# A change to a kernel

A Trainium2 kernel in Tile for eight cores. Each change is traced through the code before it is run; then its result is given, and at the end why.

## The inputs

From the reference program:

~~~python
kernel_name = 'mk_adaln_d2_jaxref_r8_0ebbdf'
~~~

The reference program's inputs, by name, type and shape, before any split over the cores:

~~~text
L0_attn_x: bfloat16 [8, 512, 128]
L0_attn_w_qkv: bfloat16 [384, 128]
L0_attn_w_out: bfloat16 [128, 128]
L0_attn_b_out: bfloat16 [128]
L0_ffn_gate_w: bfloat16 [8, 128]
L0_ffn_w1: bfloat16 [8, 128, 352]
L0_ffn_w2: bfloat16 [8, 352, 128]
L0_ffn_w3: bfloat16 [8, 128, 352]
L0_ffn_sw1: bfloat16 [128, 192]
L0_ffn_sw2: bfloat16 [192, 128]
L0_ffn_sw3: bfloat16 [128, 192]
L0_c: bfloat16 [8, 128]
L0_wmod: bfloat16 [128, 768]
L1_attn_wq_lat: bfloat16 [128, 32]
L1_attn_wk_lat: bfloat16 [128, 32]
L1_attn_wv_lat: bfloat16 [128, 32]
L1_attn_wq_heads: bfloat16 [32, 128]
L1_attn_wk_heads: bfloat16 [32, 128]
L1_attn_wv_heads: bfloat16 [32, 128]
L1_attn_w_proj: bfloat16 [128, 128]
L1_attn_b_proj: bfloat16 [128]
L1_ffn_Wr: bfloat16 [128, 8]
L1_ffn_W1: bfloat16 [8, 128, 128]
L1_ffn_W2: bfloat16 [8, 128, 128]
L1_c: bfloat16 [8, 128]
L1_wmod: bfloat16 [128, 768]
~~~

## The kernel

This version passes the check below. Parts that the changes do not touch are left out, as marked.

~~~python
import concourse.bass as bass
import concourse.tile as tile
from concourse import mybir
BF = mybir.dt.bfloat16
F32 = mybir.dt.float32
FR = mybir.dt.float32r
U32 = mybir.dt.uint32
I32 = mybir.dt.int32
AF = mybir.ActivationFunctionType
ALU = mybir.AluOpType
AX = mybir.AxisListType
ENG = mybir.EngineType
EPS = 1e-5
LMIN, LMAX = 1e-30, 1e30
def input_shard_spec():
    ax = ("core_a", "core_b", "hbm")
    return {
        "L0_attn_x": (ax, None, None),
        "L0_c": (ax, None),
        "L1_c": (ax, None),
    }
def kernel(tc: tile.TileContext, ins: dict, outs: list) -> None:
    nc = tc.nc
    out = outs[0]
    clock = {"V": 0.0, "S": 0.0, "P": 0.0, "G": 0.0}
    state = {"rec": None, "pe": 1.2, "act": None}
    def cost(e, name, args, kw):
        o = kw.get("out", args[0])
        n = 1
        for d in o.shape[1:]:
            n *= d
        if e == "P":
            src = kw.get("rhs", args[2]) if name == "matmul" else args[1]
            c = n / state["pe"] * (4 if src.dtype == F32 else 1)
            return c / 2 if name == "matmul" and src.shape[0] == 32 else max(c, 27)
        if e == "S":
            f = args[2] if name == "activation" else AF.Copy
            load = 0
            if f in (AF.Silu, AF.Exp, AF.Ln) and (f == AF.Silu) != state["act"]:
                state["act"], load = f == AF.Silu, 1283
            return load + 55 + 0.833 * n
        ins_ = [a for a in list(args[1:]) + list(kw.values()) if hasattr(a, "dtype") and hasattr(a, "shape")]
        if e == "G":
            if kw.get("op") == ALU.pow:
                return 320 + 165 * n
            return 60 + n * (2.1 if name == "tensor_tensor" else 1.1)
        psum = any("PSUM" in str(a.space) for a in ins_)
        if psum or name in ("bn_stats", "scalar_tensor_tensor", "select") or any(a.dtype in (F32, FR) and len(ins_) > 1 for a in ins_):
            return 65 + 1.04 * n + (60 if n < 64 else 0)
        return 125 if n < 64 else 70 + 0.53 * n
    class Eng:
        def __init__(self, key, eng):
            self.key, self.eng = key, eng
        def __getattr__(self, name):
            f = getattr(self.eng, name)
            def call(*args, **kw):
                if state["rec"] is not None:
                    state["rec"].append((self.key, name, f, args, kw))
                    return None
                return f(*args, **kw)
            return call
    V, S, P, G = Eng("V", nc.vector), Eng("S", nc.scalar), Eng("P", nc.tensor), Eng("G", nc.gpsimd)
    with (
        tc.sbuf_pool(name="w", bufs=1) as wp,
        tc.sbuf_pool(name="a", bufs=2) as ap_,
        tc.psum_pool(name="ps", bufs=2) as pp,
        nc.allow_low_precision("bf16 matmul operands"),
        nc.allow_non_contiguous_dma("small parameter loads"),
    ):
        made = {}
        def W(name, shape, dt=BF):
            if name not in made:
                made[name] = wp.tile(shape, dt, name=name)
            return made[name]
        def T(name, shape, dt=BF, bufs=2):
            return ap_.tile(shape, dt, name=name, tag=name, bufs=bufs)
        def PS(name="m", shape=(128, 512), dt=F32):
            return pp.tile(list(shape), dt, name=name, tag=name, bufs={"m": 4, "s": 2}[name])
        want = {"m": 0, "s": 0}
        left = {"m": 4, "s": 2}
        avail = {"m": [0.0] * 4, "s": [0.0] * 2}
        def big():
            want["s"] += 1
            return PS("s", (128, 1024))
        def free(tag, n=1):
            if state["rec"] is not None:
                state["rec"].append(("free", tag, None, (n,), {}))
            else:
                left[tag] += n
        x0 = W("x0", [128, 4, 128])
        wqkv = W("wqkv", [128, 3, 128])
        cc = W("cc", [128, 2])
        wmod = [W(f"wmod{i}", [128, 768]) for i in range(2)]
        xin = ins["L0_attn_x"][0].rearrange("(t p) d -> p t d", p=128)
        S.preload_act_table_set("natural_log_exp_and_others")
        nc.sync.dma_start(out=x0[:, 0:2], in_=xin[:, 0:2])
        nc.sync.dma_start(out=cc[:, 0:1], in_=ins["L0_c"].rearrange("o d -> d o"))
        nc.sync.dma_start(out=wqkv[:], in_=ins["L0_attn_w_qkv"].rearrange("(t p) d -> p t d", p=128))
        nc.sync.dma_start(out=wmod[0][:], in_=ins["L0_wmod"][:, :])
        nc.sync.dma_start(out=x0[:, 2:4], in_=xin[:, 2:4])
        nc.sync.dma_start(out=cc[:, 1:2], in_=ins["L1_c"].rearrange("o d -> d o"))
        nc.sync.dma_start(out=wmod[1][:], in_=ins["L1_wmod"][:, :])
        wout = W("wout", [128, 128])
        nc.sync.dma_start(out=wout[:], in_=ins["L0_attn_w_out"][:, :])
        brow = W("brow", [1, 2, 128])
        nc.sync.dma_start(out=brow[:, 0, :], in_=ins["L0_attn_b_out"].rearrange("(o d) -> o d", o=1))
        nc.sync.dma_start(out=brow[:, 1, :], in_=ins["L1_attn_b_proj"].rearrange("(o d) -> o d", o=1))
        gw = W("gw", [8, 128])
        nc.sync.dma_start(out=gw[:], in_=ins["L0_ffn_gate_w"][:, :])
        sw1 = W("sw1", [128, 256])
        sw3 = W("sw3", [128, 256])
        sw2 = W("sw2", [128, 2, 128])
        w1 = W("w1", [128, 8, 352])
        w3 = W("w3", [128, 8, 352])
        w2a = W("w2a", [128, 16, 128])
        w2b = W("w2b", [96, 8, 128])
        fw1 = W("fw1", [128, 8, 128])
        fw2 = W("fw2", [128, 8, 128])
        w2v = ins["L0_ffn_w2"]
        nc.sync.dma_start(out=sw2[:, 0, :], in_=ins["L0_ffn_sw2"][0:128, :])
        nc.sync.dma_start(out=sw2[0:64, 1, :], in_=ins["L0_ffn_sw2"][128:192, :])
        for c in range(2):
            nc.sync.dma_start(out=w2a[:, c * 8:c * 8 + 8, :],
                              in_=w2v[:, c * 128:c * 128 + 128, :].rearrange("e p d -> p e d"))
        nc.sync.dma_start(out=w2b[:], in_=w2v[:, 256:352, :].rearrange("e p d -> p e d"))
        nc.sync.dma_start(out=sw1[:, 0:192], in_=ins["L0_ffn_sw1"][:, :])
        nc.sync.dma_start(out=sw3[:, 0:192], in_=ins["L0_ffn_sw3"][:, :])
        nc.sync.dma_start(out=w1[:], in_=ins["L0_ffn_w1"].rearrange("e d h -> d e h"))
        nc.sync.dma_start(out=w3[:], in_=ins["L0_ffn_w3"].rearrange("e d h -> d e h"))
        wlat = W("wlat", [128, 3, 32])
        whd = W("whd", [96, 128])
        for i, n in enumerate("qkv"):
            nc.sync.dma_start(out=wlat[:, i, :], in_=ins[f"L1_attn_w{n}_lat"][:, :])
            nc.sync.dma_start(out=whd[32 * i:32 * i + 32, :], in_=ins[f"L1_attn_w{n}_heads"][:, :])
        wproj = W("wproj", [128, 128])
        nc.sync.dma_start(out=wproj[:], in_=ins["L1_attn_w_proj"][:, :])
        wr = W("wr", [128, 8])
        nc.sync.dma_start(out=wr[:], in_=ins["L1_ffn_Wr"][:, :])
        nc.sync.dma_start(out=fw1[:], in_=ins["L1_ffn_W1"].rearrange("e d f -> d e f"))
        nc.sync.dma_start(out=fw2[:], in_=ins["L1_ffn_W2"].rearrange("e f d -> f e d"))
        ident = W("ident", [128, 128])
        identf = W("identf", [128, 128], F32)
        onesq = W("onesq", [128, 128])
        cmask = W("cmask", [128, 128])
        V.memset(onesq[:], 1.0)
        G.affine_select(out=ident[:], in_=onesq[:], pattern=[[1, 128]], base=0,
                        channel_multiplier=-1, compare_op=ALU.is_equal, fill=0.0)
        pid_ = W("pid_", [128, 1], I32)
# ... lines 149 to 182 left out
        G.memset(sw2[64:128, 1, :], 0.0)
        def scratch(dt=F32):
            want["m"] += 1
            return PS("m", (128, 512 if dt == F32 else 1024), dt)[:, 0:512]
        sc = W("sc", [128, 2])
        modc = W("modc", [128, 2, 6], F32)
        def silu_c(L):
            ng = W(f"ng{L}", [128, 1], F32)
            V.tensor_scalar(ng[:], cc[:, L:L + 1], -1.0, 80.0, op0=ALU.mult, op1=ALU.min)
            yield
            S.activation(ng[:], ng[:], AF.Exp)
            yield
            V.tensor_scalar(ng[:], ng[:], 1.0, None, op0=ALU.add)
            V.reciprocal(ng[:], ng[:])
            V.tensor_tensor(sc[:, L:L + 1], ng[:], cc[:, L:L + 1], op=ALU.mult)
            yield
            mps = scratch()
            for i in range(6):
                P.matmul(mps[:, i:i + 1], wmod[L][:, i * 128:(i + 1) * 128], sc[:, L:L + 1], start=True, stop=True)
            yield
            V.tensor_copy(modc[:, L, :], mps[:, 0:6])
            V.tensor_scalar(modc[:, L].rearrange("p (a b) -> p a b", b=3)[:, :, 1],
                            mps[:, 0:6].rearrange("p (a b) -> p a b", b=3)[:, :, 1], 1.0, None, op0=ALU.add)
            free("m")
        def norm_rows(xt, nt, full, on_act, box):
            dt = F32 if full else BF
            st = T("st", [128, 2, 6], F32)
            mv = T("mv", [128, 2, 2], F32)
# ... lines 211 to 223 left out
            yield
            xh = T("xhf" if full else "xh", [128, 2, 128], dt)
            for t in range(nt):
                V.tensor_scalar(xh[:, t, :], xt[:, t, :], mv[:, t, 0:1], rs[:, t:t + 1],
                                op0=ALU.subtract, op1=ALU.mult)
            yield
            tp = scratch(dt)
            for t in range(nt):
                P.transpose(tp[:, t * 128:(t + 1) * 128], xh[:, t, :], (identf if full else ident)[:])
            box.append(tp)
        def norm_mod(box, nt, scale, shift, hT):
            V.tensor_scalar(hT, box[0][:, 0:nt * 128], scale, shift, op0=ALU.mult, op1=ALU.add)
            free("m")
            return
            yield
        def layer_norm(xt, nt, scale, shift, hT, on_act):
            box = []
            yield from norm_rows(xt, nt, False, on_act, box)
            yield
            yield from norm_mod(box, nt, scale, shift, hT)
            yield
        def pad(L, s, w, cp):
            w = w.rearrange("p (h d) -> p h d", d=8)
            if s == 0:
                cp(wpad[L][:, 0, :, 0:16].rearrange("p h (c d) -> p h c d", c=2),
                   w.unsqueeze(2).to_broadcast([128, 16, 2, 8]))
            else:
                cp(wpad[L][:, 1, :, 0:8], w)
        def values(L, hT, t0, on_act=False):
            vps = scratch()
            for t in range(2):
                P.matmul(vps[:, t * 128:(t + 1) * 128], hT[:, t * 128:(t + 1) * 128], wvT[L][:], start=True, stop=True)
            yield
            (S.copy if on_act else V.tensor_copy)(va[L][:, t0:t0 + 2, :, 0:8],
                                                  vps[:, 0:256].rearrange("p (t h d) -> p t h d", t=2, d=8))
            free("m")
            yield
        def wgrp(L, s, g):
            return wpad[L][:, s, 4 * g:4 * g + 4, :].rearrange("p a b -> p (a b)")
        def qk_tokens(L, hT, t0, qk, g0, ng, shift, k_act=False):
            lo = t0 * 128
            pk, pq = scratch()[:, 0:256 * ng], scratch()[:, 0:256 * ng]
# ... lines 266 to 269 left out
            dq, dk = (qk[s][:, g0:g0 + ng, lo:lo + 256] for s in range(2))
            r = lambda a: a.rearrange("p (a b) -> p a b", a=ng)
            if shift == "none":
                (S.copy if k_act else V.tensor_copy)(dk, r(pk))
# ... lines 274 to 291 left out
        def true_max(L, qk, tiles):
            for t in tiles:
                z = T(f"z{t}", [128, 4, 128], F32, bufs=1)
                V.memset(z[:], 0.0)
                nk = 4 if L == 0 else t + 1
# ... lines 297 to 315 left out
        def project(L, o, t0, nt, wo, bo, xin, xout):
            n = nt * 128
            ls = lst[:, 4 * L + t0:4 * L + t0 + nt, :]
            V.tensor_scalar(ls, o[:, :, :, 8], 1e-37, None, op0=ALU.max)
            rc = T("rc", [128, 2, 16], F32)
            V.reciprocal(rc[:, 0:nt], ls)
            yield
            on = T("on", [128, 2, 128])
            V.tensor_tensor(on[:, 0:nt].rearrange("p t (h d) -> p t h d", d=8), o[:, :, :, 0:8],
                            rc[:, 0:nt].unsqueeze(3).to_broadcast([128, nt, 16, 8]), op=ALU.mult)
            free("m")
            yield
            tp = scratch(BF)
            for t in range(nt):
                P.transpose(tp[:, t * 128:(t + 1) * 128], on[:, t, :], ident[:])
            yield
            oT = T("oT", [128, 256])
            V.tensor_copy(oT[:, 0:n], tp[:, 0:n])
            free("m")
            yield
            y = scratch()
            P.matmul(y[:, 0:n], orow[:], bo[:, 0:n], start=True, stop=False, skip_group_check=True)
            for t in range(nt):
                P.matmul(y[:, t * 128:(t + 1) * 128], oT[:, t * 128:(t + 1) * 128], wo,
                         start=False, stop=t == nt - 1, skip_group_check=True)
            yield
            V.tensor_tensor(xout, y[:, 0:n].rearrange("p (t d) -> p t d", d=128), xin, op=ALU.add)
            free("m")
            yield
# ... lines 345 to 402 left out
        def open_acc(n):
            y = scratch()[:, 0:n]
            P.matmul(y, orow[:], zrow[:, 0:n], start=True, stop=False, skip_group_check=True)
            return y
        def ffn1(xs, nt, xin, xout):
# ... lines 408 to 410 left out
            for e in range(0, 8, ne):
# ... lines 412 to 422 left out
                for k in range(ne):
                    for t in range(nt):
                        P.matmul(y[:, t * 128:t * 128 + 128], q[:, k * n + t * 128:k * n + t * 128 + 128],
                                 fw2[:, e + k, :], start=False, stop=e + k == 7, skip_group_check=True)
            yield
            V.tensor_tensor(xout, y.rearrange("p (t d) -> p t d", d=128), xin, op=ALU.add)
            free("m")
            yield
        def ffn1_one(i, hT, xin, xout, on_act):
# ... lines 432 to 435 left out
            def hidden():
                for b in range(2):
                    hid.append(scratch())
                    for k in range(4):
                        P.matmul(hid[b][:, k * 128:(k + 1) * 128], fw1[:, 4 * b + k, :], hT, start=True, stop=True)
            def relu(b):
                sl = slice(512 * b, 512 * b + 512)
                if on_act:
                    S.activation(r[:, sl], hid[b], AF.Relu)
                else:
                    V.tensor_scalar(r[:, sl], hid[b], 0.0, None, op0=ALU.max)
                free("m")
            def square(b):
                sl = slice(512 * b, 512 * b + 512)
                (V if b == 0 and on_act else G).tensor_tensor(q[:, sl], r[:, sl], r[:, sl], op=ALU.mult)
            rt = route(hT, 1, wr[:], "exp", cf[:], hidden)
            for k, _ in enumerate(rt):
                if k in (1, 2):
                    relu(2 - k)
                    square(2 - k)
                yield
            ac = W(f"ac{i}", [128, 2, 128], F32)
            for b in range(2):
                y = scratch()
                for k in range(4):
                    P.matmul(y[:, k * 128:(k + 1) * 128], q[:, 512 * b + k * 128:512 * b + (k + 1) * 128],
                             fw2[:, 4 * b + k, :], start=True, stop=True)
                yield
                for k in range(4):
                    a = ac[:, k % 2, :]
                    yk, ck = y[:, k * 128:(k + 1) * 128], cf[:, 0, 4 * b + k:4 * b + k + 1]
                    if b == 0 and k == 1:
                        V.tensor_scalar(a, yk, ck, None, op0=ALU.mult)
                    else:
                        V.scalar_tensor_tensor(a, yk, ck, xin if b == 0 and k == 0 else a, op0=ALU.mult, op1=ALU.add)
                    if k == 1:
                        yield
                free("m")
                yield
            V.tensor_tensor(xout, ac[:, 0, :], ac[:, 1, :], op=ALU.add)
            yield
        class Job:
            need = ()
            begin = None
            after = None
            dve = None
            def run(self):
                if self.begin:
                    self.begin()
                self.pe1()
                yield
                self.act()
                yield
                if self.dve:
                    self.dve()
                    yield
                self.pe2()
        class Attn0(Job):
            def __init__(self, q0, u, pr, box):
                self.q0, self.u, self.pr, self.box = q0, u, pr, box
            def pe1(self):
                g, j0 = divmod(self.pr, 2)
                q0 = self.q0
                self.s = s = big()
                for kk in range(2):
                    kt = 2 * self.u + kk
                    for a in range(2):
                        r = slice(64 * j0 + 32 * a, 64 * j0 + 32 * a + 32)
                        P.matmul(s[:, a * 512 + kk * 256:a * 512 + kk * 256 + 256],
                                 qk0[1][r, g, kt * 128:(kt + 1) * 128], qk0[0][r, g, q0 * 128:q0 * 128 + 256],
                                 start=True, stop=True)
            def act(self):
                self.p = T("p", [128, 1024], bufs=4)
                S.activation(self.p[:], self.s[:], AF.Exp, scale=128 ** -0.5)
                free("s")
            def pe2(self):
                o = self.box[0]
                for a in range(2):
                    for t in range(2):
                        for kk in range(2):
                            c0 = a * 512 + kk * 256 + t * 128
                            h = 2 * self.pr + a
                            P.matmul(o[:, t, h, :], self.p[:, c0:c0 + 128], va[0][:, 2 * self.u + kk, h, :],
                                     start=False, stop=self.u == 1 and kk == 1, skip_group_check=True)
        def open_o(box, nt):
            box.append(open_acc(144 * nt).rearrange("p (t h d) -> p t h d", t=nt, d=9))
        class Attn1(Job):
            def __init__(self, q0, nt, pr, box, safe):
                self.q0, self.nt, self.pr, self.box, self.safe = q0, nt, pr, box, safe
                self.blocks, c = [], 0
                for kt in range(q0 + nt):
                    f = max(kt, q0)
                    self.blocks.append((kt, c, f))
                    c += (q0 + nt - f) * 128
                self.c = c
            def pe1(self):
                g, j0 = divmod(self.pr, 2)
                self.s = s = big()
                for kt, c0, f in self.blocks:
                    w = (self.q0 + self.nt - f) * 128
                    for a in range(2):
                        r = slice(64 * j0 + 32 * a, 64 * j0 + 32 * a + 32)
                        P.matmul(s[:, a * 512 + c0:a * 512 + c0 + w], qk1[1][r, g, kt * 128:(kt + 1) * 128],
                                 qk1[0][r, g, f * 128:f * 128 + w], start=True, stop=True)
            def diag(self, x):
                if self.nt == 2:
                    return x[:].rearrange("p (a b c) -> p a b c", a=2, b=2)[:, :, :, 0:128]
                return x[:].rearrange("p (a b) -> p a b", a=2)[:, :, self.c - 128:self.c].unsqueeze(2)
            def act(self):
                if self.safe:
                    for a in range(2):
                        dv = self.diag(self.s)[:, a]
                        V.tensor_tensor(dv, dv, nmask[:].unsqueeze(1).to_broadcast([128, self.nt, 128]), op=ALU.add)
                self.p = T("p", [128, 1024], bufs=4)
                S.activation(self.p[:].rearrange("p (a b) -> p a b", a=2)[:, :, 0:self.c],
                             self.s[:].rearrange("p (a b) -> p a b", a=2)[:, :, 0:self.c], AF.Exp, scale=8 ** -0.5)
                free("s")
            def dve(self):
                if not self.safe:
                    dv = self.diag(self.p)
                    eng = G if self.q0 == 3 and self.pr < 7 else V
                    eng.tensor_tensor(dv, dv, cmask[:].unsqueeze(1).unsqueeze(1).to_broadcast([128, 2, self.nt, 128]),
                                      op=ALU.mult)
            def pe2(self):
                o, nt, q0 = self.box[0], self.nt, self.q0
                for a in range(2):
                    for t in range(nt):
                        bl = [b for b in self.blocks if b[2] <= q0 + t]
                        for i, (kt, c0, f) in enumerate(bl):
                            cc0 = a * 512 + c0 + (q0 + t - f) * 128
                            P.matmul(o[:, t, 2 * self.pr + a, :], self.p[:, cc0:cc0 + 128], va[1][:, kt, 2 * self.pr + a, :],
                                     start=False, stop=i == len(bl) - 1, skip_group_check=True)
        class Ffn0(Job):
            def __init__(self, rows, chunks, split, box, i):
                self.rows, self.chunks, self.split, self.box, self.i, self.last = rows, chunks, split, box, i, i == 12
            def pe1(self):
                r = self.rows
                if self.i % 3 == 2:
                    self.s1, self.s3 = scratch(), scratch()
                else:
                    s = big()
                    self.s1, self.s3 = s[:, 0:512], s[:, 512:1024]
                for i, (a, _, _, h, _) in enumerate(self.chunks):
                    P.matmul(self.s1[0:r, i * 256:(i + 1) * 256], a, h, start=True, stop=True)
                for i, (_, b, xe, _, _) in enumerate(self.chunks):
                    P.matmul(self.s3[0:r, i * 256:(i + 1) * 256], b, xe, start=True, stop=True)
            def give(self):
                free("m", 2) if self.i % 3 == 2 else free("s")
            def act(self):
                r = self.rows
                self.sl = T("sl", [128, 512], bufs=3)
                S.activation(self.sl[0:r], self.s1[0:r], AF.Silu)
                if self.split:
                    self.h3 = T("h3c", [128, 512], bufs=3)
                    S.activation(self.h3[0:r], self.s3[0:r], AF.Copy)
                    self.give()
            def dve(self):
                r = self.rows
                self.g = T("gg", [128, 512], bufs=4)
                if self.split:
                    G.tensor_tensor(self.g[0:r], self.sl[0:r], self.h3[0:r], op=ALU.mult)
                else:
                    V.tensor_tensor(self.g[0:r], self.sl[0:r], self.s3[0:r], op=ALU.mult)
                    self.give()
            def pe2(self):
                y, r = self.box[0], self.rows
                for i, c in enumerate(self.chunks):
                    for t in range(2):
                        P.matmul(y[:, t * 128:t * 128 + 128], self.g[0:r, i * 256 + t * 128:i * 256 + t * 128 + 128], c[4],
                                 start=False, stop=self.last and i == 1, skip_group_check=True)
        def ffn0_jobs(hT, xs, box, splits):
            todo = [(128, [(sw1[:, c * 128:c * 128 + 128], sw3[:, c * 128:c * 128 + 128], hT, hT, sw2[:, c, :])
                           for c in range(2)])]
            for e in range(0, 8, 2):
                for k in range(2):
                    todo.append((128, [(w1[:, e + k, c * 128:(c + 1) * 128], w3[:, e + k, c * 128:(c + 1) * 128],
                                        xs[:, e + k, :], hT, w2a[:, 8 * c + e + k, :]) for c in range(2)]))
                todo.append((96, [(w1[:, e + k, 256:352], w3[:, e + k, 256:352], xs[:, e + k, :], hT, w2b[:, e + k, :])
                                  for k in range(2)]))
            jobs = [Ffn0(r, ch, i in splits, box, i) for i, (r, ch) in enumerate(todo)]
            jobs[0].begin = lambda: box.append(open_acc(256))
            return jobs
        class Stream:
            def __init__(self, gen, prio, deps=(), at=0.0, after=None, pe=None):
                self.gen, self.prio, self.deps, self.ready, self.after, self.pe = gen, prio, list(deps), at, after, pe
                self.ops, self.done, self.last = None, False, False
                streams.append(self)
            def peek(self):
                if self.ops is None:
                    state["rec"] = self.ops = []
                    want["m"] = want["s"] = 0
                    try:
                        next(self.gen)
                    except StopIteration:
                        self.last = True
                    state["rec"] = None
                    self.want = dict(want)
            def start_time(self):
                for d in self.deps:
                    if not d.done:
                        return None
                if self.deps:
                    self.ready = max([self.ready] + [d.ready for d in self.deps])
                    self.deps = []
                self.peek()
                t = self.ready
                for tag, n in self.want.items():
                    if n > left[tag]:
                        return None
                    if n:
                        t = max(t, sorted(avail[tag])[n - 1])
                for o in self.ops:
                    if o[0] != "free":
                        return max(t, clock[o[0]])
                return t
            def issue(self, t):
                for tag, n in self.want.items():
                    left[tag] -= n
                    avail[tag] = sorted(avail[tag])[n:]
                end, prev = t, None
                if self.pe:
                    state["pe"] = self.pe
                for e, name, f, args, kw in self.ops:
                    if e == "free":
                        left[name] += args[0]
                        avail[name] += [end] * args[0]
                        continue
                    f(*args, **kw)
                    b = max(t, clock[e])
                    if prev not in (None, e) and prev != "P":
                        b = max(b, end + 120)
                    prev = e
                    clock[e] = b + cost(e, name, args, kw)
                    end = max(end, clock[e])
                self.ready = end + 150
                self.ops = None
                if self.last:
                    self.done = True
                    streams.remove(self)
                    if self.after:
                        self.after()
        streams = []
        wos = [W(f"wos{i}", [128, 128]) for i in range(2)]
        bos = [W(f"bos{i}", [1, 2, 128]) for i in range(2)]
        gT = W("gT", [128, 8])
        gB = W("gB", [128, 4, 128], F32)
        def prep0():
            tps = scratch(BF)
            for i in (1, 0, 2):
                P.transpose(tps[:, i * 128:(i + 1) * 128], wqkv[:, i, :], ident[:])
            yield
            pad(0, 1, tps[:, 128:256], S.copy)
            pad(0, 0, tps[:, 0:128], S.copy)
            S.copy(wvT[0][:], tps[:, 256:384])
            free("m")
            yield
        def prep_gates():
            gps = scratch()
            for L in range(2):
                for i, k in enumerate((2, 5)):
                    P.matmul(gps[:, (2 * L + i) * 128:(2 * L + i + 1) * 128],
                             sc[:, L:L + 1].to_broadcast([128, 128]),
                             wmod[L][:, k * 128:(k + 1) * 128], start=True, stop=True)
            yield
            gsg = W("gsg", [128, 512], F32)
            gbf = gB[:].rearrange("p a b -> p (a b)")
            V.tensor_scalar(gsg[:], gps, 0.0, -0.5, op0=ALU.is_ge, op1=ALU.add)
            yield
            V.scalar_tensor_tensor(gbf, gsg[:], 4.0, gps, op0=ALU.mult, op1=ALU.mult)
            free("m")
            yield
            V.scalar_tensor_tensor(gbf, gbf, 0.5, gsg[:], op0=ALU.max, op1=ALU.mult)
            tp2 = scratch(BF)
            P.transpose(tp2[:, 0:128], wout[:], ident[:])
            yield
            V.tensor_tensor(wos[0][:], gB[:, 0, :], tp2[:, 0:128], op=ALU.mult)
            free("m")
            for L in range(2):
                V.tensor_tensor(bos[L][:], gB[0:1, 2 * L, :].unsqueeze(1).to_broadcast([1, 2, 128]),
                                brow[:, L, :].unsqueeze(1).to_broadcast([1, 2, 128]), op=ALU.mult)
            yield
            G.tensor_tensor(wos[1][:], gB[:, 2, :], wproj[:], op=ALU.mult)
            yield
            for e in range(0, 8, 4):
                G.tensor_tensor(w2b[:, e:e + 4], w2b[:, e:e + 4], gbc(96, 1, 4), op=ALU.mult)
                yield
            G.tensor_tensor(sw2[:], sw2[:], gbc(128, 1, 2), op=ALU.mult)
            yield
            for e in range(0, 8, 4):
                G.tensor_tensor(fw2[:, e:e + 4], fw2[:, e:e + 4], gbc(128, 3, 4), op=ALU.mult)
                yield
        def gbc(p, r, n):
            return gB[0:p, r, :].unsqueeze(1).to_broadcast([p, n, 128])
        def prep_fold():
            for e in range(0, 8, 4):
                for c in (0, 8):
                    V.tensor_tensor(w2a[:, c + e:c + e + 4], w2a[:, c + e:c + e + 4], gbc(128, 1, 4), op=ALU.mult)
                    yield
                    yield
        def prep1():
            tp3 = scratch(BF)
            P.transpose(tp3[:, 0:8], gw[:], ident[0:8, 0:8])
            P.transpose(tp3[0:96, 128:256], wlat[:].rearrange("p a b -> p (a b)"), ident[:])
            yield
            V.tensor_copy(gT[:], tp3[:, 0:8])
            latT = W("latT", [96, 128])
            V.tensor_copy(latT[:], tp3[0:96, 128:256])
            free("m")
            yield
            for i in range(3):
                p = scratch()
                r = slice(32 * i, 32 * i + 32)
                P.matmul(p[:, 0:128], latT[r, :], whd[r, :], start=True, stop=True)
                yield
                if i < 2:
                    pad(1, i, p[:, 0:128], V.tensor_copy)
                else:
                    V.tensor_copy(wvT[1][:], p[:, 0:128])
                free("m")
                yield
        xa = W("xa", [128, 4, 128], F32)
        xb = W("xb", [128, 4, 128], F32)
        xc = W("xc", [128, 4, 128], F32)
        yo1 = W("yo1", [128, 384])
        yo2 = W("yo2", [128, 130])
        qk0 = [W(f"qk0{s}", [128, 4, 512], FR) for s in range(2)]
        qk1 = [W(f"qk1{s}", [128, 4, 512]) for s in range(2)]
        nmask = W("nmask", [128, 128])
        nmaskq = W("nmaskq", [128, 128])
        xs0 = [W(f"xs0{i}", [128, 8, 256]) for i in range(2)]
        xs1 = [W("xs10", [128, 8, 256])]
        def layers(safe, early_send=None):
            sh0, sh1 = ("max", "max") if safe else ("self", "none")
            hT = [W(f"hTa{i}", [128, 256], FR) for i in range(2)]
            h1 = [W(f"h1{i}", [128, 256]) for i in range(2)]
            h3 = [W(f"h3{i}", [128, 256]) for i in range(2)]
            h4 = [W(f"h4{i}", [128, 256 if i == 0 else 128]) for i in range(3)]
            c0 = [W(f"c0{i}", [128, 2, 8]) for i in range(2)]
            cf = W("cf0", [128, 2, 8], F32)
            c1 = W("c10", [128, 2, 8])
            bo = [b[:].rearrange("p a b -> p (a b)") for b in bos]
            pair = lambda x, hf: x[:, 2 * hf:2 * hf + 2, :]
            oA, oB, yA, yB, o1, o2, o3 = [], [], [], [], [], [], []
            state["act"] = None
            for e in clock:
                clock[e] = 0.0
            clock["V"] = 0.0 if safe else 1800.0
            A = [Attn0(0, u, pr, oA) for u in range(2) for pr in range(8)]
            B = [Attn0(2, u, pr, oB) for u in range(2) for pr in range(8)]
            FA = ffn0_jobs(h1[0][:], xs0[0], yA, (2, 4, 6, 8, 10, 12))
            FB = ffn0_jobs(h1[1][:], xs0[1], yB, (3, 6, 9, 12))
            C = [Attn1(0, 2, pr, o1, safe) for pr in range(8)]
            D = [Attn1(2, 1, pr, o2, safe) for pr in range(8)]
            E = [Attn1(3, 1, pr, o3, safe) for pr in range(8)]
            for js, box, n in ((A, oA, 2), (B, oB, 2), (C, o1, 2), (D, o2, 1), (E, o3, 1)):
                js[0].begin = lambda box=box, n=n: open_o(box, n)
            jobs = A + B + FA + FB + C + D + E
            def qk0g(hf, g, n, k_act=False):
                return qk_tokens(0, hT[hf][:], 2 * hf, qk0, g, n, sh0, k_act)
            new = Stream
            pre = [] if safe else [new(silu_c(0), 0, at=2900.0), new(prep0(), 1, at=3400.0)]
            nb = [[], []]
            n0, n1 = (new(norm_mod(nb[hf], 2, modc[:, 0, 1:2], modc[:, 0, 0:1], hT[hf][:]), 0,
                          [new(norm_rows(pair(x0, hf), 2, True, True, nb[hf]), 2 * hf, at=(2700.0, 4300.0)[hf])] + pre[:1])
                      for hf in range(2))
            g00 = new(qk0g(0, 0, 1, not safe), 0, [n0] + pre[1:])
            g01 = new(qk0g(0, 1, 1), 1, [n0, g00])
            v0 = new(values(0, hT[0][:], 0, not safe), 1, [n0] + pre[1:])
            g02 = new(qk0g(0, 2, 2), 1, [g01])
            g10 = new(qk0g(1, 0, 2), 1, [n1, g02])
            v1 = new(values(0, hT[1][:], 2), 1, [n1, v0])
            g12 = new(qk0g(1, 2, 2), 1, [g10])
            if safe:
                tm = new(true_max(0, qk0, range(4)), 1, [g12, v0, v1])
                A[0].need = [tm]
                prep = fold = None
            else:
                A[0].need = [g00, v0]
                A[2].need, A[4].need, A[8].need, A[12].need = [g01], [g02], [g10, v1], [g12]
                s1 = new(silu_c(1), 3, [g12])
                prep = new(prep_gates(), 3, [s1])
                fold = new(prep_fold(), 3, [prep])
                p1 = new(prep1(), 3, [g12])
            def after_attn0(hf, o):
                def f():
                    a = new(project(0, o[0], 2 * hf, 2, wos[0][:], bo[0], pair(x0, hf), pair(xa, hf)), 0,
                            [] if safe else [prep], at=jend(hf * 16 + 15))
                    b = new(layer_norm(pair(xa, hf), 2, modc[:, 0, 4:5], modc[:, 0, 3:4], h1[hf][:], False), 0, [a])
                    c = new(route(h1[hf][:], 2, gT[:], "tanh" if hf else "exp", c0[hf][:]), 0, [b] if safe else [b, p1])
                    F = FB if hf else FA
                    F[0].need = [b] if safe else [b, fold]
                    for e in range(0, 8, 2):
                        c = new(scaled(h1[hf][:], c0[hf], 2, xs0[hf], e), 0, [c])
                        for i in range(1 + 3 * e // 2, 4 + 3 * e // 2):
                            F[i].need = [c]
                return f
            def chain1(hf, y):
                V.tensor_tensor(pair(xb, hf), y[0].rearrange("p (t d) -> p t d", d=128), pair(xa, hf), op=ALU.add)
                free("m")
                yield
                yield from layer_norm(pair(xb, hf), 2, modc[:, 1, 1:2], modc[:, 1, 0:1], h3[hf][:], False)
                for g in (0, 2):
                    yield from qk_tokens(1, h3[hf][:], 2 * hf, qk1, g, 2, sh1)
                    yield
                yield from values(1, h3[hf][:], 2 * hf)
                if safe:
                    yield
                    yield from true_max(1, qk1, (2 * hf, 2 * hf + 1))
            def after_ffn0(hf, y):
                def f():
                    (D if hf else C)[0].need = [new(chain1(hf, y), 0, at=jend(32 + 13 * hf + 12))]
                return f
            def y1(t0, nt):
                return yo1[:, t0 * 128:(t0 + nt) * 128].rearrange("p (t d) -> p t d", d=128)
            def chain2(i, t0, nt, o, on_act):
                yield from project(1, o[0], t0, nt, wos[1][:], bo[1], xb[:, t0:t0 + nt, :], xc[:, t0:t0 + nt, :])
                yield from layer_norm(xc[:, t0:t0 + nt, :], nt, modc[:, 1, 4:5], modc[:, 1, 3:4], h4[i][:], on_act)
                if i:
                    dst = yo2[:, 0:128] if i == 2 else yo1[:, 256:384]
                    yield from ffn1_one(i, h4[i][:], xc[:, t0, :], dst, on_act)
                else:
                    yield from route(h4[i][:], nt, wr[:], "exp", cf[:])
                    G.tensor_tensor(c1[:], cf[:], half[:, 0:nt * 8].rearrange("p (a b) -> p a b", b=8), op=ALU.pow)
                    yield
                    yield from scaled(h4[i][:], c1, nt, xs1[i][:])
                    yield from ffn1(xs1[i], nt, xc[:, t0:t0 + nt, :], y1(t0, nt))
            count = []
            def sent():
                count.append(1)
                if len(count) == 2 and early_send:
                    early_send()
            A[15].after, B[15].after = after_attn0(0, oA), after_attn0(1, oB)
            FA[12].after, FB[12].after = after_ffn0(0, yA), after_ffn0(1, yB)
            C[7].after = lambda: new(chain2(0, 0, 2, o1, False), 2, at=jend(65), after=sent)
            D[7].after = lambda: new(chain2(1, 2, 1, o2, False), 1, at=jend(73), after=sent)
            E[7].after = lambda: new(chain2(2, 3, 1, o3, True), 0, at=jend(81))
            ends = {}
            def jend(k):
                return ends.get(k, 0.0)
            nxt = [0]
            active = []
            def admit():
                while nxt[0] < len(jobs):
                    k = nxt[0]
                    if active and not active[-1].began:
                        return
                    j = jobs[k]
                    boundary = {16: 0, 32: 15, 45: 31, 58: 44, 66: 57, 74: 65}
                    if k in boundary and boundary[k] and boundary[k] not in ends:
                        return
                    if any(not n.done for n in j.need):
                        return
                    def fin(k=k, j=j):
                        ends[k] = active_by[k].ready
                        if j.after:
                            j.after()
                    ffn = isinstance(j, Ffn0)
                    st = new(j.run(), 1, list(j.need), after=fin, pe=2.0 if ffn else 1.2)
                    st.ready = max([0.0] + [n.ready for n in j.need])
                    st.began = False
                    active_by[k] = st
                    active.append(st)
                    nxt[0] += 1
            active_by = {}
            while streams or nxt[0] < len(jobs):
                admit()
                best = None
                for s in list(streams):
                    t = s.start_time()
                    if t is not None:
                        key = (t + 100 * s.prio, s.prio)
                        if best is None or key < best[0]:
                            best = (key, s, t)
                if best is None:
                    raise RuntimeError(f"stuck {nxt} {len(streams)} {left} {[(x.prio, x.want if x.ops is not None else None) for x in streams]}")
                best[1].began = True
                best[1].issue(best[2])
        ev1 = W("ev1", [128, 8, 384])
        ev2 = W("ev2", [128, 8, 130])
        okt = W("okt", [128, 128], F32)
        def check(sl, col):
            lv, ov = lst[:, sl, :], okt[:].rearrange("p (a b) -> p a b", b=16)[:, sl, :]
            V.tensor_scalar(ov, lv, LMIN, None, op0=ALU.is_gt)
            V.scalar_tensor_tensor(ov, lv, LMAX, ov, op0=ALU.is_lt, op1=ALU.mult)
            V.tensor_reduce(yo2[:, 128 + col:129 + col], okt[:, sl.start * 16:sl.stop * 16], axis=AX.X, op=ALU.add)
        def store(ev, t0, nt):
            if nt == 1:
                nc.sync.dma_start(out=out[:, t0 * 128:(t0 + 1) * 128, :].rearrange("r p d -> p r d"), in_=ev[:, :, 0:128])
            else:
                for t in range(nt):
                    nc.sync.dma_start(out=out[:, (t0 + t) * 128:(t0 + t + 1) * 128, :].rearrange("r p d -> p r d"),
                                      in_=ev[:, :, t * 128:(t + 1) * 128])
        groups = [list(range(8))]
        def gather(ev, yo):
            with tc.collective(replica_groups=groups, shared_outs=[ev[:]], sems=1) as col:
                (recv,) = col.sems
                inc = col.remote_dma_broadcast_einops(ev[:], yo[:], remote_sem=recv, repeat="R p f -> S p R f")
                col.wait_inc(recv, 16, acquire=[ev[:]])
        def early():
            gather(ev1, yo1)
            store(ev1, 0, 3)
            check(slice(0, 7), 0)
        with tc.manual_schedule(engines={ENG.Activation, ENG.PE, ENG.DVE, ENG.Pool}):
            layers(False, early)
            check(slice(7, 8), 1)
            gather(ev2, yo2)
# ... lines 942 to 950 left out
        rd = tc.alloc_semaphore("flag_read", fresh=True)
# ... lines 952 to 969 left out
~~~

## The check

Each version is built for the chip and then run in the instruction-level simulator with its race detector on. The run must end, and the outputs must be finite and agree with the reference within bounds. A version can fail by a data race, a semaphore race, a deadlock, NaN or inf, wrong values, a read of memory that it has not written, or a refusal by the build. The simulator fills memory that was never written with NaN and refuses most reads of bytes that still belong to an earlier tile. Tile gives a tile its slot at its first write; tiles of one tag take their slots in the order in which the code first writes them, while other ready work may be reordered; a deadlock over slots is found when the kernel is built.

## Change 1, to the kernel above

~~~diff
--- before.py
+++ after.py
@@ -72,13 +72,17 @@
             if name not in made:
                 made[name] = wp.tile(shape, dt, name=name)
             return made[name]
-        def T(name, shape, dt=BF, bufs=2):
+        SB = {"p": 5, "sl": 4, "gg": 5, "h3c": 4}
+        def T(name, shape, dt=BF, bufs=3):
+            if name in SB:
+                want[name] += 1
+                bufs = SB[name]
             return ap_.tile(shape, dt, name=name, tag=name, bufs=bufs)
         def PS(name="m", shape=(128, 512), dt=F32):
             return pp.tile(list(shape), dt, name=name, tag=name, bufs={"m": 4, "s": 2}[name])
-        want = {"m": 0, "s": 0}
-        left = {"m": 4, "s": 2}
-        avail = {"m": [0.0] * 4, "s": [0.0] * 2}
+        left = dict(SB, m=4, s=2)
+        want = {tag: 0 for tag in left}
+        avail = {tag: [0.0] * n for tag, n in left.items()}
         def big():
             want["s"] += 1
             return PS("s", (128, 1024))
@@ -517,6 +521,7 @@
                             h = 2 * self.pr + a
                             P.matmul(o[:, t, h, :], self.p[:, c0:c0 + 128], va[0][:, 2 * self.u + kk, h, :],
                                      start=False, stop=self.u == 1 and kk == 1, skip_group_check=True)
+                free("p")
         def open_o(box, nt):
             box.append(open_acc(144 * nt).rearrange("p (t h d) -> p t h d", t=nt, d=9))
         class Attn1(Job):
@@ -565,6 +570,7 @@
                             cc0 = a * 512 + c0 + (q0 + t - f) * 128
                             P.matmul(o[:, t, 2 * self.pr + a, :], self.p[:, cc0:cc0 + 128], va[1][:, kt, 2 * self.pr + a, :],
                                      start=False, stop=i == len(bl) - 1, skip_group_check=True)
+                free("p")
         class Ffn0(Job):
             def __init__(self, rows, chunks, split, box, i):
                 self.rows, self.chunks, self.split, self.box, self.i, self.last = rows, chunks, split, box, i, i == 12
@@ -594,15 +600,18 @@
                 self.g = T("gg", [128, 512], bufs=4)
                 if self.split:
                     G.tensor_tensor(self.g[0:r], self.sl[0:r], self.h3[0:r], op=ALU.mult)
+                    free("h3c")
                 else:
                     V.tensor_tensor(self.g[0:r], self.sl[0:r], self.s3[0:r], op=ALU.mult)
                     self.give()
+                free("sl")
             def pe2(self):
                 y, r = self.box[0], self.rows
                 for i, c in enumerate(self.chunks):
                     for t in range(2):
                         P.matmul(y[:, t * 128:t * 128 + 128], self.g[0:r, i * 256 + t * 128:i * 256 + t * 128 + 128], c[4],
                                  start=False, stop=self.last and i == 1, skip_group_check=True)
+                free("gg")
         def ffn0_jobs(hT, xs, box, splits):
             todo = [(128, [(sw1[:, c * 128:c * 128 + 128], sw3[:, c * 128:c * 128 + 128], hT, hT, sw2[:, c, :])
                            for c in range(2)])]
@@ -623,7 +632,8 @@
             def peek(self):
                 if self.ops is None:
                     state["rec"] = self.ops = []
-                    want["m"] = want["s"] = 0
+                    for tag in want:
+                        want[tag] = 0
                     try:
                         next(self.gen)
                     except StopIteration:
@@ -812,10 +822,10 @@
             else:
                 A[0].need = [g00, v0]
                 A[2].need, A[4].need, A[8].need, A[12].need = [g01], [g02], [g10, v1], [g12]
-                s1 = new(silu_c(1), 3, [g12])
-                prep = new(prep_gates(), 3, [s1])
+                s1 = new(silu_c(1), 0, [g10])
+                prep = new(prep_gates(), 1, [s1])
                 fold = new(prep_fold(), 3, [prep])
-                p1 = new(prep1(), 3, [g12])
+                p1 = new(prep1(), 1, [g12])
             def after_attn0(hf, o):
                 def f():
                     a = new(project(0, o[0], 2 * hf, 2, wos[0][:], bo[0], pair(x0, hf), pair(xa, hf)), 0,
@@ -866,8 +876,8 @@
                     early_send()
             A[15].after, B[15].after = after_attn0(0, oA), after_attn0(1, oB)
             FA[12].after, FB[12].after = after_ffn0(0, yA), after_ffn0(1, yB)
-            C[7].after = lambda: new(chain2(0, 0, 2, o1, False), 2, at=jend(65), after=sent)
-            D[7].after = lambda: new(chain2(1, 2, 1, o2, False), 1, at=jend(73), after=sent)
+            C[7].after = lambda: new(chain2(0, 0, 2, o1, False), 0, at=jend(65), after=sent)
+            D[7].after = lambda: new(chain2(1, 2, 1, o2, False), 0, at=jend(73), after=sent)
             E[7].after = lambda: new(chain2(2, 3, 1, o3, True), 0, at=jend(81))
             ends = {}
             def jend(k):
~~~

### Trace

1. Hunks in order.
 - `T`: a table `SB` gives p 5, sl 4, gg 5, h3c 4. Calls for those tags add to `want`, and the default `bufs` goes from 2 to 3.
 - `left`, `want`, `avail`: gain the four SBUF tags beside m 4 and s 2.
 - `Attn0.pe2`, `Attn1.pe2`: add `free("p")`.
 - `Ffn0.dve`: adds `free("h3c")` on the split branch and `free("sl")` always. `Ffn0.pe2` adds `free("gg")`.
 - `peek`: resets every tag of `want`.
 - `layers`: `s1` takes prio 0 and depends on g10; `prep` and `p1` take prio 1.
 - `C[7].after`, `D[7].after`: prio 0 instead of 2 and 1.

2. Name resolution. `T` reads `want`, which is bound after the definition, but no call precedes `want = {tag: 0 for tag in left}`. `T("p", [128, 1024], bufs=4)` still passes 4, and `bufs = SB[name]` replaces it. `T(f"z{t}", ..., bufs=1)` is not in `SB` and keeps 1.

3. Space. Added bytes per partition: p 2048, sl 1024, gg 1024, h3c 1024, so 5120. The printed default tags add xhf 1024, xh 512, on 512, oT 512, rc 128 and small ones, near 3 KiB. Tags in left-out lines cannot be summed. The large printed tensors are w1 and w3 at 5632 each, w2a 4096, qk0 16384, qk1 8192, xs0 8192, xs1 4096 and ev1 6144. They are far below the roughly 208 KiB that the Trainium skill's SBUF page gives as usable. No printed total approaches the limit.

4. Does each counted tile get exactly one free?
 - p: `act` of either attention class makes one and `pe2` of the same job frees one. In the safe pass `act` and `pe2` are the same code, so the balance holds.
 - sl: made in `Ffn0.act`, freed in `dve` on both branches.
 - h3c: made only under `if self.split`, freed only under the same test.
 - gg: made in `dve`, freed in `pe2`.
 After the first `layers` call the counts are back at 5, 4, 5, 4, so `layers(True)` starts whole. Their `avail` lists may hold old times; these move estimated times, and through them the order in which steps are written, but not the counts.

5. Is the freeing late enough? During recording, `free` appends an entry after the instructions of that step. `issue` restores `left[name]` only after the earlier calls `f(*args, **kw)`. So a p slot is counted free after its last reading matmul has been written. First trips: if no `pe2` were written among them, jobs A[0] to A[4] would take p from 5 to 0. A[5]'s `act` would then have want p 1 > left 0, so `start_time` would return None until some `pe2` is written. A sixth write is therefore written after a reader of an earlier tile. That closes the reuse on the side of emission.

6. Can the new gates form a ring that ends in `stuck`? `act` of attention holds s and wants p; p comes back in `pe2`, which wants nothing. `Ffn0.act` holds s or 2 m and wants sl (and h3c); these come back in `dve`, which wants gg; gg comes back in `pe2`, which wants nothing. The order s/m, sl/h3c, gg, nothing is acyclic. The middle trip i = 5 takes 2 m at once beside the y accumulator and at most another accumulator: 2 + 2 = 4. Last trip i = 12 uses s (12 % 3 = 0). No cycle.

7. Slots released out of order. Split jobs multiply on GPSIMD, the others on VectorE, so a later gg may be freed before an earlier one. If a new gg then waited for the earlier one's slot, VectorE would wait for a PE matmul whose operand comes from GPSIMD's multiply. That multiply waits on `sl` and `h3`, both from ScalarE. A ring would need that old `pe2`, or what feeds it, to sit behind work that waits for VectorE, for example the new job's own `pe2`; the older job is normally ready first, and the cap leaves few in flight. No cycle can be shown.

8. Data moved by `s1` and `prep`. `silu_c(1)` reads `cc[:, 1:2]` and `wmod[1]`, both loaded by DMAs written before; Tile orders those. It writes `sc` column 1, `modc[:, 1]` and its own `ng1`. `prep_gates` reads `sc` columns 0 and 1: column 1 by `[s1]`, column 0 because s1 follows g10, n1 and `pre[:1]`. `project(0)` still depends on `prep`, and FA[0], FB[0] still depend on `fold`. `route` of layer 0 keeps `p1`. Writers still precede readers.

9. PSUM m with the earlier preparation. `prep_gates` holds gps, frees it, then takes tp2 in the next step; `prep1` takes and frees one at a time. Neither holds an m while wanting another, so they cannot close a ring with oA and the two-bank `qk_tokens`.

10. The raised chains. `chain2(0)` ends in `ffn1`, parts of which are left out, and `chain2(1)` in `ffn1_one` with `route` left out. The printed `relu` frees each hid without asking for m, and each y in the second half is freed after VectorE only. Whether `route` asks for another m while hid is held is not printed. Priority enters only as `t + 100 * s.prio`, so the shift is at most 200 ns in choosing.

11. Does that shift reorder E? E[0] to E[6] mask on GPSIMD and E[7] on VectorE, and `E[7].after` starts the reader of o3. The modelled mask costs 60 + 256 × 2.1 = 598 against an `act` of 55 + 0.833 × 1024 = 908, so E[6] normally leads. The `pow` of chain2(0) is modelled at 320 + 165 × 16 = 2960 on GPSIMD. If it landed just ahead of E[6]'s mask, E[7]'s `pe2` could be written first and `project` could read o3 early. This depends on the computed times through left-out steps; the ordering hazard stands in both versions. It stays possible, not shown.

12. Early send. `sent` still needs both chains, each ended by `streams.remove` before `after`, so yo1 and lst rows 4 to 6 are written before `gather(ev1, yo1)` and `check(slice(0, 7), 0)`. `early` runs with recording off, so its calls are emitted directly.

13. Weighing. The counts balance, the gates are acyclic and moved reads keep their writers. The riskiest new access is the fifth-slot reuse of p, closed by `free("p")` after the `pe2` matmuls; the residual doubts are the E[6]/E[7] order and m inside left-out `route`. A pass is the forecast.

Verdict before the run: it passes the check (chance of passing: 79 in 100).

### Result

The version passed the check.

## Why change 1 passed

A near version deadlocked:

~~~text
concourse.bass_interp.DeadlockException: Deadlock detected!
Tile p_1888 (needed by I-1896, InstActivation from kernel.py::663) is waiting for a slot of tag 'p' (without tag= or offset=, a tile's tag is its name) of pool 'a' (bufs=4); all of that tag's slots are held by p_1799, p_1822, p_1856, p_1871.
Tile s_1906 (needed by I-1917, InstMatmult from kernel.py::663) is waiting for a slot of tag 's' (without tag= or offset=, a tile's tag is its name) of pool 'ps' (bufs=2); all of that tag's slots are held by s_1872, s_1889.
If the tiles on a line above must be live at the same time, raise bufs= for their tag or give some of them another tag.
[cut]
~~~

From that version to this one:

~~~diff
--- before.py
+++ after.py
@@ -73,11 +73,15 @@
                 made[name] = wp.tile(shape, dt, name=name)
             return made[name]
-        def T(name, shape, dt=BF, bufs=2):
+        SB = {"p": 5, "sl": 4, "gg": 5, "h3c": 4}
+        def T(name, shape, dt=BF, bufs=3):
+            if name in SB:
+                want[name] += 1
+                bufs = SB[name]
             return ap_.tile(shape, dt, name=name, tag=name, bufs=bufs)
         def PS(name="m", shape=(128, 512), dt=F32):
             return pp.tile(list(shape), dt, name=name, tag=name, bufs={"m": 4, "s": 2}[name])
-        want = {"m": 0, "s": 0}
-        left = {"m": 4, "s": 2}
-        avail = {"m": [0.0] * 4, "s": [0.0] * 2}
+        left = dict(SB, m=4, s=2)
+        want = {tag: 0 for tag in left}
+        avail = {tag: [0.0] * n for tag, n in left.items()}
         def big():
             want["s"] += 1
@@ -518,4 +522,5 @@
                             P.matmul(o[:, t, h, :], self.p[:, c0:c0 + 128], va[0][:, 2 * self.u + kk, h, :],
                                      start=False, stop=self.u == 1 and kk == 1, skip_group_check=True)
+                free("p")
         def open_o(box, nt):
             box.append(open_acc(144 * nt).rearrange("p (t h d) -> p t h d", t=nt, d=9))
@@ -566,4 +571,5 @@
                             P.matmul(o[:, t, 2 * self.pr + a, :], self.p[:, cc0:cc0 + 128], va[1][:, kt, 2 * self.pr + a, :],
                                      start=False, stop=i == len(bl) - 1, skip_group_check=True)
+                free("p")
         class Ffn0(Job):
             def __init__(self, rows, chunks, split, box, i):
@@ -595,7 +601,9 @@
                 if self.split:
                     G.tensor_tensor(self.g[0:r], self.sl[0:r], self.h3[0:r], op=ALU.mult)
+                    free("h3c")
                 else:
                     V.tensor_tensor(self.g[0:r], self.sl[0:r], self.s3[0:r], op=ALU.mult)
                     self.give()
+                free("sl")
             def pe2(self):
                 y, r = self.box[0], self.rows
@@ -604,4 +612,5 @@
                         P.matmul(y[:, t * 128:t * 128 + 128], self.g[0:r, i * 256 + t * 128:i * 256 + t * 128 + 128], c[4],
                                  start=False, stop=self.last and i == 1, skip_group_check=True)
+                free("gg")
         def ffn0_jobs(hT, xs, box, splits):
             todo = [(128, [(sw1[:, c * 128:c * 128 + 128], sw3[:, c * 128:c * 128 + 128], hT, hT, sw2[:, c, :])
@@ -624,5 +633,6 @@
                 if self.ops is None:
                     state["rec"] = self.ops = []
-                    want["m"] = want["s"] = 0
+                    for tag in want:
+                        want[tag] = 0
                     try:
                         next(self.gen)
~~~

The place most likely to break was the raised priority of `chain2`, `s1`, `prep` and `p1`: it changes the order in which the program's own list scheduler writes instructions under `tc.manual_schedule`. In the near version that order let a fifth `p` be written while four were still live. The message says so: `p_1888`, needed by a ScalarE activation, waits because p_1799, p_1822, p_1856 and p_1871 hold all slots (bufs=4), and `s_1906` waits because s_1872 and s_1889 hold both `s` slots. Likely the `pe2` matmuls that would release a `p` came later in the written PE order than the matmul needing `s_1906`, while that `s` needs the blocked activation; the printed part of the message does not show this edge.

There `want`, `left` and `avail` knew only `m` and `s`, so nothing stopped the scheduler from writing that `act`. Here `want[name] += 1` with `if n > left[tag]: return None` withholds an `act` when five `p` are out, and `free("p")` gives a count back only in the step that writes the reading `pe2` matmuls. So each reuse is written after a reader of an earlier tile. The counts for `sl`, `h3c` and `gg` do the same. By the code, gating is probably the protection more than the fifth slot, but neither was run alone, and the default `bufs` also went from 2 to 3.

On a chip. No chip run of this version is shown, and a pass in the simulator leaves that open.

The trace in hindsight. The forecast was right; steps 4, 5 and 6 decided it. Step 11's "55 + 0.833 × 1024 = 908" holds: `n` comes from the output, whose slice is `[:, :, 0:self.c]`; for E, c is 4 × 128 = 512, so n is 1024 and the cost is 55 + 853 = 908. Its mask, 256 × 2.1 + 60 = 598, and pow, 2960, hold too. Step 3's default-tag sum also omits left-out tags, as it says. Step 9's "Neither holds an m while wanting another" holds: `prep_gates` frees gps in one step and takes tp2 in the next, and `prep1` frees tp3 first. Step 10's "only" is a small slip: the key is `(t + 100 * s.prio, s.prio)`, so the priority also breaks ties. Steps 10 and 11 rested on left-out lines; the pass shows that neither doubt made this version fail. Step 7 ended on a guess, settled by the pass.

To carry over. When a kernel writes its own schedule and priorities change, check that every rotating tag whose slots can all be held when a further tile is written ahead of their last readers is counted before a tile is written, and that its count returns only with the step that writes the tile's last reader.
